# A change to a kernel

A Trainium2 kernel in raw Bass. Each change is traced through the code before it is run; then its result is given, and at the end why.

## The inputs

From the reference program:

~~~python
kernel_name = 'mk_gnn_ffn_d1_gnn_r8_9b589e'
~~~

The reference program's inputs, by name, type and shape:

~~~text
x: float32 [6250, 256]
src: int32 [200000]
dst: int32 [200000]
edge_attr_4: float32 [200000, 4]
edge_attr_8: float32 [200000, 8]
node_vec1: float32 [6250, 1]
L0_gnn_W_sc0: float32 [64, 64]
L0_gnn_W_sc1: float32 [64, 64]
L0_gnn_W_lin1_0: float32 [64, 64]
L0_gnn_W_lin1_1: float32 [64, 64]
L0_gnn_fc_w0: float32 [8, 64]
L0_gnn_fc_w1: float32 [64, 256]
L0_gnn_W_lin2_0: float32 [128, 64]
L0_gnn_W_lin2_1: float32 [128, 64]
L0_ffn_router_w: float32 [8, 256]
L0_ffn_w1: float32 [8, 256, 256]
L0_ffn_b1: float32 [8, 256]
L0_ffn_w2: float32 [8, 256, 256]
L0_ffn_b2: float32 [8, 256]
~~~

## The kernel

This version passes the check below. Parts that the changes do not touch are left out, as marked.

~~~python
from contextlib import ExitStack
import numpy as np
import concourse.bass as bass
from concourse import mybir
F32 = mybir.dt.float32
F32R = mybir.dt.float32r
I32 = mybir.dt.int32
U32 = mybir.dt.uint32
ALU = mybir.AluOpType
ACT = mybir.ActivationFunctionType
AX = mybir.AxisListType
P = 128
N, E = 6250, 200000
MUL, NB, RN = 64, 8, 64
D = 4 * MUL
Y = 2 * D
NT = -(-N // P)
SUBS, QS = 4, 4
WIN = QS * P
GROUP = SUBS * WIN
GT = SUBS * QS
NG = -(-E // GROUP)
BLK = 4
NBLK = -(-NG // BLK)
NGP = NBLK * BLK
EPAD = NGP * GROUP
RANKS = P // SUBS
NE, TOPK = 8, 2
CT = 2
CW = CT * P
NC = -(-NT // CT)
NTP = NC * CT
NPAD = NTP * P
STEP_NODES = CW // BLK
# ... lines 35 to 38 left out
C_S = float(np.float32(np.sin(np.pi / 8.0)))
C_X = float(np.float32(np.cos(np.pi / 8.0)))
INV_M = 1.0 / np.sqrt(MUL)
OUT_SCALE = float(C_X / np.sqrt(2 * MUL) / np.sqrt(16.0) / np.sqrt(RN))
INV_SQRT3 = float(1.0 / np.sqrt(3.0))
HID_SCALE = float(1.0 / np.sqrt(NB))
WINDOW_AT = [2 * (pos % 2) + pos // 2 for pos in range(SUBS)]
# ... lines 46 to 51 left out
DRIFT = 32
JLOW = -DRIFT
JCOLS = 64 + 2 * DRIFT
def since(eng, sem, value):
    if not isinstance(value, int) or value > 0:
        eng.wait_ge(sem, value)
def unrolled(step):
    for g in range(NG):
        step(g // 8, g % 8)
def by_groups(eng, step):
    for i in range(2):
        for s in range(8):
            step(i, s)
    with eng.Fori(2, NG // 8) as i:
        for s in range(8):
            step(i, s)
    for s in range(NG % 8):
        step(NG // 8, s)
class Chain:
    def __init__(self, eng, sem):
        self.eng, self.sem, self.count = eng, sem, 0
    def then(self, ins):
        self.count += 1
        ins.then_inc(self.sem, 1)
        self.eng.wait_ge(self.sem, self.count)
def gnn_moe(nc, x, z, zt, src, dst, dst_nat, firsts, bases, sh, e8, wlin, wsc, fc0, fc1, w_l20, w_l21,
            router_t, w1, b1, w2, b2, out):
    h_table = nc.dram_tensor("h_table", (NT * P, D), F32, kind="Internal").ap()
    xnT_d = nc.dram_tensor("xnT_d", (NC, P, CT, D), F32, kind="Internal").ap()
    y_sums = nc.dram_tensor("y_sums", (NPAD, Y), F32, kind="Internal").ap()
    with ExitStack() as whole:
        def sb(name, shape, dt=F32, ctx=whole):
            return ctx.enter_context(nc.sbuf_tensor(name, shape, dt))
        def semw(name):
            return whole.enter_context(nc.semaphore(name))
        zcol = sb("zcol", [P, NTP])
        ident = sb("ident", [P, P])
        ones = sb("ones", [P, P])
        eps_col = sb("eps_col", [P, 1])
        wl2 = sb("wl2", [P, 2, MUL])
        wsc_s = sb("wsc_s", [P, 2, P])
        router_s = sb("router_s", [P, 2, NE])
        b1_s = sb("b1_s", [P, NE, 2])
        b2_s = sb("b2_s", [NE, D])
        fc0_s = sb("fc0_s", [48, P])
        fc1_s = sb("fc1_s", [P, D])
        riota = sb("riota", [P, RANKS])
        jota = sb("jota", [P, JCOLS])
        eighth = sb("eighth", [P, NE])
        rank = sb("rank", [P, NG * GT])
        ncol = sb("ncol", [P, NG])
        flag = sb("flag", [1, 1], I32)
        src_s = [sb(f"src_s{k}", [P, BLK * GT], I32) for k in range(2)]
        sh_s = [sb(f"sh_s{k}", [P, BLK * GT, 4]) for k in range(2)]
        zrow = sb("zrow", [P, CW])
        e8_s = [sb(f"e8_s{v}", [48, WIN]) for v in range(2)]
        src_in = [semw(f"src_in{k}") for k in range(2)]
        sh_in = [semw(f"sh_in{k}") for k in range(2)]
        e8_in = [semw(f"e8_in{v}") for v in range(2)]
        moe_w_in = semw("moe_w_in")
        xnT_out = semw("xnT_out")
        XNT_STORES = 6
        zrow_in = semw("zrow_in")
        def load_src(sp, b, half):
            sp.dma_start(src_s[half][:, :], src[bass.ds(b, 1), :, :].rearrange("b p t -> (b p) t")).then_inc(src_in[half], 16)
        def load_sh(sp, b, half):
            sp.dma_start(sh_s[half][:, :, :].rearrange("p t c -> p (t c)"), sh[bass.ds(b, 1), :, :].rearrange("b p t -> (b p) t")).then_inc(sh_in[half], 16)
        def load_z(sp, c):
            sp.dma_start(zrow[:, :], z[:, bass.ds(c * CW, CW)].to_broadcast((P, CW))).then_inc(zrow_in, 16)
        def load_e8(sp, g, v):
            for h in range(2):
                sp.dma_start(e8_s[v][32 * h:32 * h + 2 * NB, :], e8[bass.ds(g, 1), h, :, :].rearrange("g f e -> (g f) e")).then_inc(e8_in[v], 16)
        with ExitStack() as cx, ExitStack() as c1:
            X_all = sb("X_all", [P, NT, D], ctx=cx)
            def s1(name, shape, dt=F32):
                return sb(name, shape, dt, c1)
            def sem(name):
                return c1.enter_context(nc.semaphore(name))
            LOADS = [(0, 3), (3, 7), (7, 14), (14, 21), (21, 28), (28, 35), (35, 42), (42, 49)]
            PAIRS = NC
            st = s1("st", [P, NT, 6])
            mv = s1("mv", [P, NT, 2])
            rz = s1("rz", [P, NT])
            std = s1("std", [P, NT])
            wlin_s = s1("wlin_s", [P, 2, P])
            xn = [s1(f"xn{u}", [P, CT, D]) for u in range(3)]
# ... lines 138 to 146 stand in the diff
            ncol_i = s1("ncol_i", [P, NG], I32)
            nodes = s1("nodes", [P, 1])
            off = s1("off", [P, NG])
            bad = s1("bad", [P, 8])
            tps = [c1.enter_context(nc.psum_tensor(f"tps{u}", [P, CT, D], F32)) for u in range(2)]
            lin_ps = [c1.enter_context(nc.psum_tensor(f"lin_ps{u}", [P, CT, D], F32)) for u in range(2)]
# ... lines 153 to 159 stand in the diff
                sem("xn_ready"), sem("tr_ready"), sem("xnT_ready"), sem("lin_ready"), sem("h_ready"))
            h_out = [sem(f"h_out{u}") for u in range(4)]
            bad_ready, bad_ps = sem("bad_ready"), sem("bad_ps")
            def pair_tiles(p):
                return min(CT, NT - CT * p)
            def load_of(t):
                return next(c for c, (a, b) in enumerate(LOADS) if a <= t < b)
            with nc.Block() as block:
                @block.sync
# ... lines 169 to 184 stand in the diff
                                load_sh(sp, k, k)
                                load_e8(sp, k, k)
                            load_z(sp, 0)
                    for u in range(4):
                        sp.wait_ge(h_out[u], 16 * len(range(u, PAIRS, 4)))
                @block.gpsimd
                def _(pool):
                    xt = x.rearrange("(t p) d -> p t d", p=P)
                    for c, (a, b) in enumerate(LOADS[:3]):
                        pool.dma_start(X_all[:, a:b, :], xt[:, a:b, :]).then_inc(x_in[c], 16)
                    chain = Chain(pool, pool_step)
                    chain.then(pool.memset(ident[:, :], 0.0))
                    pool.memset(ones[:, :], 1.0)
# ... lines 198 to 242 stand in the diff
                    act.dma_start(wlin_s[:, :, :], wlin).then_inc(w_in, 16)
                    act.dma_start(wsc_s[:, :, :], wsc).then_inc(wl_in, 16)
                    act.dma_start(wl2[:, 0, :], w_l20).then_inc(wl_in, 16)
                    for h in range(2):
                        act.dma_start(wl2[(1 - h) * MUL:(2 - h) * MUL, 1, :], w_l21[h * MUL:(h + 1) * MUL, :]).then_inc(wl_in, 16)
                    act.wait_ge(w_in, 16)
                    act.mul(wlin_s[:, :, :], wlin_s[:, :, :], float(INV_M)).then_inc(w_scaled, 1)
                    act.wait_ge(const_ready, 1)
                    def deviation(c):
                        a, b = LOADS[c]
                        act.wait_ge(var_ready, c + 1)
                        act.activation(std[:, a:b], mv[:, a:b, 1], ACT.Sqrt, bias=eps_col[:, 0:1]).then_inc(std_ready, 1)
                    def h_of(p):
                        u, n = p % 4, pair_tiles(p)
                        act.wait_ge(lin_ready, p + 1)
                        since(act, h_out[u], 16 * (p // 4))
                        act.copy(hrow[u][:, 0:n, :], lin_ps[p % 2][:, 0:n, :]).then_inc(h_ready, 1)
                    deviation(0)
                    done = 1
                    for p in range(PAIRS):
                        n = pair_tiles(p)
                        while done < len(LOADS) and done <= load_of(CT * p + n - 1) + 1:
                            deviation(done)
                            done += 1
                        act.wait_ge(tr_ready, p + 1)
                        act.copy(X_all[:, CT * p:CT * p + n, :], tps[p % 2][:, 0:n, :]).then_inc(xnT_ready, 1)
                        if p > 0:
                            h_of(p - 1)
                        if p == 6:
                            act.dma_start(router_s[:, :, :], router_t).then_inc(wl_in, 16)
                            act.dma_start(b1_s[:, :, :], b1).then_inc(wl_in, 16)
                            act.dma_start(b2_s[:, :], b2).then_inc(wl_in, 16)
                            for h in range(2):
                                act.dma_start(fc0_s[32 * h:32 * h + 2 * NB, :], fc0).then_inc(wl_in, 16)
                            for h in range(2):
                                act.dma_start(fc1_s[h * RN:(h + 1) * RN, :], fc1).then_inc(wl_in, 16)
                        if p == 14:
                            act.wait_ge(wl_in, 16 * 11)
                            act.mul(wsc_s[:, :, :], wsc_s[:, :, :], float(INV_M * C_S))
                            act.mul(wl2[0:MUL, 0, :], wl2[0:MUL, 0, :], OUT_SCALE)
                            act.mul(wl2[MUL:P, 0, :], wl2[MUL:P, 0, :], OUT_SCALE * INV_SQRT3)
                            act.mul(wl2[:, 1, :], wl2[:, 1, :], OUT_SCALE)
                    h_of(PAIRS - 1)
                @block.tensor
                def _(pe):
                    pe.wait_ge(pool_const, 1)
                    pe.wait_ge(w_scaled, 1)
                    def lin(p):
                        pe.wait_ge(xnT_ready, p + 1)
                        since(pe, h_ready, p - 1)
                        for t in range(pair_tiles(p)):
                            for b in range(2):
                                last = pe.matmul(lin_ps[p % 2][:, t, b * P:(b + 1) * P], X_all[:, CT * p + t, b * P:(b + 1) * P], wlin_s[:, b, :], start=True, stop=True)
                        last.then_inc(lin_ready, 1)
                    for p in range(PAIRS):
                        pe.wait_ge(xn_ready, p + 1)
                        since(pe, xnT_ready, p - 1)
                        for t in range(pair_tiles(p)):
                            for b in range(2):
                                last = pe.transpose(tps[p % 2][:, t, b * P:(b + 1) * P], xn[p % 3][:, t, b * P:(b + 1) * P], ident[:, :])
                        last.then_inc(tr_ready, 1)
                        if p > 0:
                            lin(p - 1)
                        if p == PAIRS // 2:
                            pe.wait_ge(bad_ready, 1)
                            pe.matmul(flag_ps[0:1, 0:1], bad[:, 4:5], ones[:, 0:1], start=True, stop=True).then_inc(bad_ps, 1)
                    lin(PAIRS - 1)
                @block.vector
                def _(dve):
                    chain = Chain(dve, dve_step)
                    dve.memset(eps_col[:, :], EPS).then_inc(const_ready, 1)
                    def stats(c):
                        dve.wait_ge(x_in[c], 16)
                        for t in range(*LOADS[c]):
                            last = dve.bn_stats(st[:, t, :], X_all[:, t, :])
                        last.then_inc(bn_done, 1)
                        dve.wait_ge(bn_done, c + 1)
# ... lines 320 to 325 stand in the diff
                        if c + 1 < len(LOADS):
                            stats(c + 1)
                        dve.wait_ge(std_ready, c + 1)
                        chain.then(dve.reciprocal(rz[:, a:b], std[:, a:b]))
                        chain.then(dve.tensor_tensor(rz[:, a:b], rz[:, a:b], zcol[:, a:b], ALU.mult))
                        for t in range(a, b):
                            p = t // CT
                            if t % CT == 0:
                                since(dve, tr_ready, p - 2)
# ... lines 335 to 340 stand in the diff
            def s2(name, shape, dt=F32):
                return sb(name, shape, dt, c2)
            def sem(name):
                return c2.enter_context(nc.semaphore(name))
            w1_hi = s2("w1_hi", [P, NE, 2, D], F32R)
            w1_lo = s2("w1_lo", [P, NE, 2, D], F32R)
            w2_s = s2("w2_s", [P, NE, 2, D])
            xnT = s2("xnT", [P, CT, D])
            hid = [s2(f"hid{v}", [P, 2, WIN]) for v in range(2)]
            xs = [s2(f"xs{v}", [P, QS, SUBS, D]) for v in range(2)]
            mid = [s2(f"mid{q}", [P, SUBS, Y]) for q in range(QS)]
            eq = s2("eq", [P, GT, RANKS])
            sel = [s2(f"sel{v}", [P, GT, 4, RANKS]) for v in range(2)]
            part = [s2(f"part{k}", [P, Y]) for k in range(8)]
            S = s2("S", [P, S_COLS])
            yT = s2("yT", [P, 4, CW])
            X = [s2(f"X{k}", [P, CT, D]) for k in range(2)]
            X_last = s2("X_last", [P, 1, D])
            tn = s2("tn", [P, CT, D])
            tnT = s2("tnT", [P, 2, CW])
            t_hi = [s2(f"t_hi{k}", [P, 2, CW], F32R) for k in range(2)]
            t_lo = [s2(f"t_lo{k}", [P, 2, CW], F32R) for k in range(2)]
            g_s = [s2(f"g_s{k}", [P, 2, CW]) for k in range(2)]
            st2 = s2("st2", [P, CT, 6])
            mv2 = s2("mv2", [P, CT, 2])
            std2 = s2("std2", [P, CT])
            rstd2 = s2("rstd2", [P, CT])
            rest, prob = s2("rest", [P, CT, NE]), s2("prob", [P, CT, NE])
            pick = [s2(f"pick{n}", [P, CT, NE]) for n in range(2)]
            top = [s2(f"top{n}", [P, CT]) for n in range(3)]
            comb = [s2(f"comb{k}", [P, CT, NE]) for k in range(2)]
            combT = s2("combT", [NE, CW])
            before = s2("before", [P, P])
            dcol_i = s2("dcol_i", [P, 1], I32)
            dcol = s2("dcol", [P, 1])
            first = s2("first", [P, 2])
            row_s = [s2(f"row_s{k}", [P, 1], U32) for k in range(2)]
            w_ps = [c2.enter_context(nc.psum_tensor(f"w_ps{k}", [P, 2, 2, D], F32)) for k in range(2)]
            y_ps = c2.enter_context(nc.psum_tensor("y_ps", [P, Y], F32))
            pair = c2.enter_context(nc.psum_tensor("pair", [P, 2, 512], F32))
            misc = pair[:, 0, :]
            h_ps = pair[:, 1, :].rearrange("p (m n) -> p m n", m=2)
            e_ps = c2.enter_context(nc.psum_tensor("e_ps", [P, CT, D], F32))
            pool_went_on, dve_went_on, g_went_on = sem("pool_went_on"), sem("dve_went_on"), sem("g_went_on")
            xs_in = [[sem(f"xs_in{v}{q}") for q in range(QS)] for v in range(2)]
            hid_mm, silu_done, w_mm, eq_done, sel_done, mid_done, y_mm, part_done = (
                sem("hid_mm"), sem("silu_done"), sem("w_mm"), sem("eq_done"), sem("sel_done"), sem("mid_done"), sem("y_mm"), sem("part_done"))
            S_done, yT_mm, yT_taken, o_mm, o_taken = sem("S_done"), sem("yT_mm"), sem("yT_taken"), sem("o_mm"), sem("o_taken")
            X_in = [sem(f"X_in{k}") for k in range(2)]
            X_last_in, xnT_in = sem("X_last_in"), sem("xnT_in")
            bn2, var2, std_done, norm_step, tn_done, X_done = sem("bn2"), sem("var2"), sem("std_done"), sem("norm_step"), sem("tn_done"), sem("X_done")
            tnT_mm, tnT_taken, logit_mm, shift_step, shifted, powered, top_step, comb_done = (
                sem("tnT_mm"), sem("tnT_taken"), sem("logit_mm"), sem("shift_step"), sem("shifted"), sem("powered"), sem("top_step"), sem("comb_done"))
            combT_mm, combT_taken, bias_mm, bias_added = sem("combT_mm"), sem("combT_taken"), sem("bias_mm"), sem("bias_added")
            up_mm, gelu_done, down_mm, acc_done = sem("up_mm"), sem("gelu_done"), sem("down_mm"), sem("acc_done")
            out_done = [sem(f"out_done{k}") for k in range(2)]
            out_last = sem("out_last")
            stage_in = [sem(f"stage_in{k}") for k in range(2)]
            w_masked, w_hi_done, w_lo_done = sem("w_masked"), sem("w_hi_done"), sem("w_lo_done")
            t_masked, t_hi_done, t_lo_done = sem("t_masked"), sem("t_hi_done"), sem("t_lo_done")
            g_const, g_zero, g_cleared, g_in, g_src, g_gather, g_old, g_put = (
                sem("g_const"), sem("g_zero"), sem("g_cleared"), sem("g_in"), sem("g_src"), sem("g_gather"), sem("g_old"), sem("g_put"))
            g_hid, g_silu, g_w, g_sel, g_row, g_sum, g_new, g_dve, g_y_in, g_out = (
                sem("g_hid"), sem("g_silu"), sem("g_w"), sem("g_sel"), sem("g_row"), sem("g_sum"), sem("g_new"), sem("g_dve"), sem("g_y_in"), sem("g_out"))
            LASTC = NC - 1
            TOP_STEPS = 17
            def tiles_of(c):
                return NT - CT * LASTC if isinstance(c, int) and c == LASTC else CT
            def x_tile(c, k):
                return X_last if isinstance(c, int) and c == LASTC else X[k]
            def reached(c):
                if isinstance(c, int):
                    return [d for d in REACH if 0 <= BLK * c + d < NG]
                return list(REACH)
            def yT_mms(pe, c, k, half, sources):
                n, begun = 0, False
                for ub in (2 * half, 2 * half + 1):
                    to = misc[:, (ub % 2) * CW:(ub % 2 + 1) * CW]
                    for slot, a, b, at in sources:
                        last = pe.matmul(to[:, a:b], part[slot][:, ub * P:(ub + 1) * P], at, start=not begun, stop=True, skip_group_check=True)
# ... lines 421 to 460 left out
            def w_upper(e):
                return part[7][:, :].rearrange("p (b n) -> p b n", b=2) if e % 2 else X[1][:, :, :]
# ... lines 463 to 469 left out
            def mask_w1(dve, e):
# ... lines 471 to 474 left out
                dve.tensor_tensor(w1_lo[:, e, :, :], g_s[e % 2][:, :, :], w_upper(e), ALU.subtract).then_inc(w_lo_done, 1)
# ... lines 476 to 481 left out
            def mask_t(dve, c, k, n):
# ... lines 483 to 485 left out
                dve.tensor_tensor(t_lo[k][:, :, 0:n], tnT[:, :, 0:n], tn[:, :, 0:n], ALU.subtract).then_inc(t_lo_done, 1)
# ... lines 487 to 497 left out
            def residuals(dve, c, xb, tiles):
                dve.tensor_tensor(xb[:, 0:tiles, :], misc[:, 0:tiles * D].rearrange("p (t d) -> p t d", t=tiles), xb[:, 0:tiles, :], ALU.add).then_inc(o_taken, 1)
# ... lines 500 to 504 left out
                dve.sem_inc(dve_went_on, 1)
# ... lines 506 to 508 left out
            def norms(dve, c, xb, tiles):
                dve.reciprocal(rstd2[:, 0:tiles], std2[:, 0:tiles]).then_inc(norm_step, 1)
                dve.wait_ge(norm_step, c + 1)
                for t in range(tiles):
                    last = dve.tensor_scalar(tn[:, t, :], xb[:, t, :], mv2[:, t, 0:1], rstd2[:, t:t + 1], ALU.subtract, ALU.mult)
                last.then_inc(tn_done, 1)
                dve.wait_ge(tn_done, c + 1)
                dve.tensor_tensor(xb[:, 0:tiles, :], xb[:, 0:tiles, :], tn[:, 0:tiles, :], ALU.add).then_inc(X_done, 1)
            def shifts(dve, c, tiles):
                logit = misc[:, 0:tiles * NE].rearrange("p (t e) -> p t e", e=NE)
                dve.tensor_reduce(top[0][:, 0:tiles], logit, AX.X, ALU.max).then_inc(shift_step, 1)
                dve.wait_ge(shift_step, c + 1)
                dve.tensor_tensor(rest[:, 0:tiles, :], logit, top[0][:, 0:tiles, None].to_broadcast((P, tiles, NE)), ALU.subtract).then_inc(shifted, 1)
            def choose(dve, c, k, tiles):
# ... lines 523 to 527 left out
                def wide(col):
                    return col[:, 0:tiles, None].to_broadcast((P, tiles, NE))
                index = eighth[:, None, :].to_broadcast((P, tiles, NE))
                pr, re = prob[:, 0:tiles, :], rest[:, 0:tiles, :]
                t0, t1, t2 = (col[:, 0:tiles] for col in top)
                step(dve.tensor_reduce(t0, pr, AX.X, ALU.add))
                step(dve.reciprocal(t0, t0))
                step(dve.tensor_tensor(pr, pr, wide(top[0]), ALU.mult))
                left = pr
                for n in range(TOPK):
                    pk = pick[n][:, 0:tiles, :]
                    step(dve.tensor_reduce(top[n][:, 0:tiles], left, AX.X, ALU.max))
                    step(dve.tensor_tensor(pk, left, wide(top[n]), ALU.is_equal))
                    step(dve.tensor_tensor(pk, pk, index, ALU.mult))
                    step(dve.tensor_reduce(t2, pk, AX.X, ALU.max))
                    step(dve.tensor_tensor(pk, index, wide(top[2]), ALU.is_equal))
                    if n == 0:
                        step(dve.scalar_tensor_tensor(re, pk, -2.0, pr, ALU.mult, ALU.add))
                        left = re
                dve.tensor_tensor(pick[0][:, 0:tiles, :], pick[0][:, 0:tiles, :], pick[1][:, 0:tiles, :], ALU.add)
                step(dve.tensor_tensor(t2, t0, t1, ALU.add))
                dve.tensor_tensor(pick[0][:, 0:tiles, :], pick[0][:, 0:tiles, :], pr, ALU.mult)
                step(dve.tensor_scalar(t2, t2, 1e-12, None, ALU.max))
                step(dve.reciprocal(t2, t2))
                dve.tensor_tensor(comb[k][:, 0:tiles, :], pick[0][:, 0:tiles, :], wide(top[2]), ALU.mult).then_inc(comb_done, 1)
            def bias_add(dve, c, xb, tiles):
                dve.tensor_tensor(xb[:, 0:tiles, :], misc[:, 0:tiles * D].rearrange("p (t d) -> p t d", t=tiles), xb[:, 0:tiles, :], ALU.add).then_inc(bias_added, 1)
            def accumulate(dve, c, k, e, xb, tiles):
                for t in range(tiles):
                    last = dve.scalar_tensor_tensor(xb[:, t, :], e_ps[:, t, :], comb[k][:, t, e:e + 1], xb[:, t, :], ALU.mult, ALU.add)
                last.then_inc(acc_done, 1)
            def products(dve, w, x_rows, m):
# ... lines 560 to 563 left out
                dve.tensor_tensor(mk[:, :, 0:8:7, :], wk[:, :, 0:2, :], x_rows[:, :, None, 0:MUL].to_broadcast((P, n, 2, MUL)), ALU.mult)
                dve.tensor_tensor(mk[:, :, 1:4, :], wk[:, :, 2, None, :].to_broadcast((P, n, 3, MUL)), vec, ALU.mult)
                return dve.tensor_tensor(mk[:, :, 4:7, :], wk[:, :, 3, None, :].to_broadcast((P, n, 3, MUL)), vec, ALU.mult)
            def segment(pe, c, acc, lhs, m, first):
                to = acc.rearrange("p (b u) -> p b u", u=MUL)
                if c == 0:
                    return pe.matmul(to[:, 0:8:2, :], lhs, m[:, 0:D], start=first, stop=False, skip_group_check=True)
                moving = m[:, D:Y].rearrange("p (b u) -> p b u", u=MUL)[:, c - 1:4:4 - c, :]
                return pe.matmul(to[:, 1:2 * c + 2:2 * c, :], lhs, moving, start=False, stop=False, skip_group_check=True)
# ... lines 573 to 579 left out
            with nc.Block() as block:
                @block.sync
                def _(sp):
                    bad = sp.value_load(flag[0:1, 0:1], min_val=0, max_val=1)
                    with sp.If(bad == 0):
                        xt = x.rearrange("(t p) d -> p t d", p=P)
                        ot = out.rearrange("(t p) d -> p t d", p=P)
                        def load_chunk(c, k, j):
                            if isinstance(c, int) and c == LASTC:
                                sp.dma_start(X_last[:, :, :], xt[:, CT * c:NT, :]).then_inc(X_last_in, 16)
                            else:
# ... lines 591 to 594 left out
                                sp.dma_start(X[k][:, :, :], xt[:, bass.ds(CT * c, CT), :]).then_inc(X_in[k], 16)
                            since(sp, o_mm, c)
                            sp.dma_start(xnT[:, :, :], xnT_d[bass.ds(c, 1), :, :, :].rearrange("c p t f -> p (c t) f")).then_inc(xnT_in, 16)
                        def store_chunk(c, k):
# ... lines 599 to 601 left out
                            else:
                                sp.dma_start(ot[:, bass.ds(CT * c, CT), :], X[k][:, :, :]).then_inc(out_done[k], 16)
                        def step(i, s):
# ... lines 605 to 622 left out
                            if not isinstance(g, int) or g + 2 < NG:
# ... lines 624 to 634 left out
                    with sp.Else():
# ... lines 636 to 643 left out
                        with sp.Fori(0, NBLK) as b:
                            for col in range(BLK * GT):
                                r, q, pos = col // GT, col % GT // SUBS, col % SUBS
                                par, h, n = pos // 2, pos % 2, b * (BLK * GT) + col
                                sp.dma_start(e8_s[0][0:NB, 0:P], e8[bass.ds(b * BLK + r, 1), h, par * NB:(par + 1) * NB, q * P:(q + 1) * P].rearrange("g f e -> (g f) e")).then_inc(g_in, 16)
                                with nc.allow_non_contiguous_dma(reason="one value a partition"):
                                    sp.dma_start(src_s[0][:, 0:1], src[bass.ds(b, 1), :, col:col + 1].rearrange("b p t -> (b p) t")).then_inc(g_src, 16)
                                    sp.dma_start(dcol_i[:, :], dst[:, bass.ds(n, 1)]).then_inc(g_src, 16)
                                sp.dma_start(sh_s[0][:, 0, :], sh[bass.ds(b, 1), :, col * 4:col * 4 + 4].rearrange("b p t -> (b p) t")).then_inc(g_src, 16)
                                sp.wait_ge(g_put, 16 * (n + 1))
                                sp.sem_inc(g_went_on, 1)
                        with sp.Fori(0, NC) as c:
                            for t in range(CT):
                                sp.dma_start(part[t][:, :], y_sums[bass.ds((CT * c + t) * P, P), :]).then_inc(g_y_in, 16)
                            sp.dma_start(X[0][:, :, :], x.rearrange("(t p) d -> p t d", p=P)[:, bass.ds(CT * c, CT), :]).then_inc(g_y_in, 16)
                            sp.dma_start(xnT[:, :, :], xnT_d[bass.ds(c, 1), :, :, :].rearrange("c p t f -> p (c t) f")).then_inc(g_y_in, 16)
                            sp.wait_ge(acc_done, NE * c + NE)
                            sp.dma_start(out.rearrange("(t p) d -> p t d", p=P)[:, bass.ds(CT * c, CT), :], X[0][:, :, :]).then_inc(g_out, 16)
                            sp.wait_ge(g_out, 16 * c + 16)
                            sp.sem_inc(g_went_on, 1)
                @block.gpsimd
                def _(pool):
                    def hold(sem, value):
                        pool.wait_ge(sem, value)
                        pool.sem_inc(pool_went_on, 1)
                    bad = pool.value_load(flag[0:1, 0:1], min_val=0, max_val=1)
                    with pool.If(bad == 0):
                        def step(i, s):
# ... lines 672 to 674 left out
                            for q in range(QS):
                                if not isinstance(g, int) or g >= 2:
                                    hold(mid_done, 4 * g + q - 7)
                                for pos in range(SUBS):
                                    if isinstance(g, int) and g * GROUP + WINDOW_AT[pos] * WIN >= E:
                                        continue
                                    pool.indirect_dma_start(xs[v][:, q, pos, :], None, h_table,
                                                            bass.IndirectOffsetOnAxis(ap=src_s[half][:, r * GT + q * SUBS + pos:r * GT + q * SUBS + pos + 1], axis=0)
                                                            ).then_inc(xs_in[v][q], 16)
                        by_groups(pool, step)
                    with pool.Else():
                        pool.affine_select(out=before[:, :], in_=ones[:, :], compare_op=ALU.is_gt, fill=0.0,
                                           base=0, pattern=[[-1, P]], channel_multiplier=1).then_inc(g_const, 1)
                        with pool.Fori(0, NGP * GT) as s:
# ... lines 689 to 698 left out
                        pool.wait_ge(g_put, 16 * NGP * GT)
                @block.scalar
                def _(act):
                    bad = act.value_load(flag[0:1, 0:1], min_val=0, max_val=1)
                    with act.If(bad == 0):
# ... lines 704 to 741 left out
                        def step(i, s):
                            g, b, r, half = 8 * i + s, 2 * i + s // 4, s % 4, s // 4
                            cm, _, es = experts(i, s)
                            more = not isinstance(g, int) or g + 1 < NG
# ... lines 746 to 773 left out
                        take_part(NG - 1, (NG - 1) % 8, NBLK - 1, (NG - 1) % 4)
# ... lines 775 to 796 left out
                    with act.Else():
# ... lines 798 to 800 left out
                        with act.Fori(0, NGP * GT) as s:
# ... lines 802 to 821 left out
                def _(pe):
                    bad = pe.value_load(flag[0:1, 0:1], min_val=0, max_val=1)
                    with pe.If(bad == 0):
# ... lines 825 to 839 left out
                        def sum_up(g, v, q):
# ... lines 841 to 843 left out
                            for c in range(4):
                                for pos in range(SUBS):
                                    last = segment(pe, c, y_ps[pos * RANKS:(pos + 1) * RANKS, :], sel[v][:, q * SUBS + pos, c, :], mid[q][:, pos, :], q == 0)
                            last.then_inc(y_mm, 1)
                        def to_yT(c, k, half):
                            pe.wait_ge(part_done, BLK * c + 5 if not isinstance(c, int) else min(NG, BLK * c + 5))
# ... lines 850 to 885 left out
                        def step(i, s):
                            g, v, b, r, half = 8 * i + s, s % 2, 2 * i + s // 4, s % 4, s // 4
                            cm, km, es = experts(i, s)
                            more = not isinstance(g, int) or g + 1 < NG
                            kA, cA = 1 - half, b - 1
                            second_layer(g, v, 0)
                            if not isinstance(g, int) or g > 0:
                                sum_up(g - 1, 1 - v, QS - 1)
# ... lines 894 to 939 left out
                        sum_up(NG - 1, (NG - 1) % 2, QS - 1)
# ... lines 941 to 980 left out
                    with pe.Else():
# ... lines 982 to 984 left out
                        with pe.Fori(0, NGP * GT) as s:
# ... lines 986 to 1021 left out
                def _(dve):
                    bad = dve.value_load(flag[0:1, 0:1], min_val=0, max_val=1)
                    with dve.If(bad == 0):
                        def compare(g):
                            since(dve, sel_done, 4 * g)
                            dve.tensor_tensor(eq[:, :, :], riota[:, None, :].to_broadcast((P, GT, RANKS)),
                                              rank[:, bass.ds(g * GT, GT)][:, :, None].to_broadcast((P, GT, RANKS)), ALU.is_equal).then_inc(eq_done, 1)
                        def select(g, v, half, r, i, q):
# ... lines 1030 to 1034 left out
                            at = r * GT + q * SUBS
                            dve.tensor_tensor(sel[v][:, q * SUBS:(q + 1) * SUBS, :, :], eq[:, q * SUBS:(q + 1) * SUBS, None, :].to_broadcast((P, SUBS, 4, RANKS)),
                                              sh_s[half][:, at:at + SUBS, :, None].to_broadcast((P, SUBS, 4, RANKS)), ALU.mult).then_inc(sel_done, 1)
                        def messages(g, v, k, q):
                            dve.wait_ge(w_mm, 4 * g + q + 1)
                            full = not isinstance(g, int) or g < NG - 1
                            dve.wait_ge(xs_in[v][q], 64 * k + 64 if full else 64 * k + 16 * len([p for p in range(SUBS) if g * GROUP + WINDOW_AT[p] * WIN < E]))
                            since(dve, y_mm, 4 * g + q - 3)
                            products(dve, w_ps[q % 2][:, :, :, :].rearrange("p a h n -> p (a h) n"), xs[v][:, q, :, :], mid[q][:, :, :]).then_inc(mid_done, 1)
                        def place(c):
                            since(dve, yT_mm, 2 * c)
                            dve.wait_ge(zrow_in, 16 * c + 16)
                            for d in reached(c):
                                a, b = REACH[d]
                                lo = a - STEP_NODES * d - JLOW
                                last = dve.scalar_tensor_tensor(S[:, S_AT[d]:S_AT[d] + b - a], jota[:, lo:lo + b - a], ncol[:, bass.ds(BLK * c + d, 1)],
                                                                zrow[:, a:b], ALU.is_equal, ALU.mult)
# ... lines 1052 to 1146 left out
                    with dve.Else():
# ... lines 1148 to 1151 left out
                        with dve.Fori(0, NGP * GT) as s:
# ... lines 1153 to 1157 left out
                            dve.tensor_scalar(S[:, 0:P], dcol[:, 0:1].to_broadcast((P, P)), 1.0, None, ALU.mult).then_inc(g_sel, 1)
                            dve.tensor_scalar(row_s[0][:, :], dcol[:, :], 1.0, None, ALU.mult).then_inc(g_row, 1)
# ... lines 1160 to 1162 left out
                            for c in range(4):
                                last = dve.tensor_scalar(sel[0][:, c, :, :], same.rearrange("p (a r) -> p a r", a=4), sh_s[0][:, 0, c:c + 1], None, ALU.mult)
                            last.then_inc(g_sel, 1)
                            step(3, dve.scalar_tensor_tensor(S[:, 2 * P:3 * P], same, 1.0, before[:, :], ALU.mult, ALU.mult, accum_out=first[:, 0:1]))
                            step(4, dve.tensor_scalar(first[:, 1:2], first[:, 0:1], SKIP, dcol[:, 0:1], ALU.mult, ALU.add))
# ... lines 1168 to 1173 left out
                            dve.tensor_tensor(part[0][:, :], part[1][:, :], y_ps[:, :], ALU.add).then_inc(g_new, 1)
                        with dve.Fori(0, NC) as c:
                            for t in range(CT):
                                last = dve.tensor_scalar(S[:, t * P:(t + 1) * P], ident[:, :], zcol[:, bass.ds(CT * c + t, 1)], None, ALU.mult)
# ... lines 1178 to 1180 left out
                            residuals(dve, c, X[0], CT)
                            dve.wait_ge(std_done, c + 1)
                            norms(dve, c, X[0], CT)
# ... lines 1184 to 1191 left out
                            bias_add(dve, c, X[0], CT)
                            dve.wait_ge(bias_added, c + 1)
                            for e in range(NE):
# ... lines 1195 to 1197 left out
                                accumulate(dve, c, 0, e, X[0], CT)
def kernel(x, src, dst, edge_attr_4, edge_attr_8, node_vec1, L0_gnn_W_sc0, L0_gnn_W_sc1, L0_gnn_W_lin1_0,
# ... lines 1200 to 1209 left out
    def by_tile(a):
        a = np.asarray(a)
        a = a.reshape((NGP, SUBS, P, QS) + a.shape[1:])[:, WINDOW_AT]
# ... lines 1213 to 1223 left out
    dst_pad = padded(dst, EPAD, N - 1)
    dst_nat = padded(dst_pad[:NG * GROUP], EPAD + GROUP, NPAD)
    dst_nat[NG * GROUP] = N - 1
    starts = dst_nat[:NG * GROUP + WIN:WIN]
    here = starts[:-1].reshape(NG, SUBS)
    in_place = here[:, WINDOW_AT]
    e8 = padded(edge_attr_8, EPAD).reshape(NGP, 2, 2, P, QS, NB)
    w_sc = [on_diagonal(L0_gnn_W_sc0, L0_gnn_W_sc1), on_diagonal(L0_gnn_W_sc1, L0_gnn_W_sc1)]
    w_lin = [on_diagonal(L0_gnn_W_lin1_0, L0_gnn_W_lin1_1), on_diagonal(L0_gnn_W_lin1_1, L0_gnn_W_lin1_1)]
    arrays = {
# ... lines 1234 to 1237 left out
        "dst": np.moveaxis(by_tile(dst_pad), 1, 0).reshape(P, NGP * GT),
        "dst_nat": dst_nat,
        "firsts": np.stack([here, starts[1:].reshape(NG, SUBS)], axis=1),
        "bases": np.concatenate([in_place.reshape(SUBS, NG), in_place.T]),
# ... lines 1242 to 1261 left out
~~~

## The check

Each version is built for the chip and then run in the instruction-level simulator with its race detector on. The run must end, and the outputs must be finite and agree with the reference within bounds. A version can fail by a data race, a semaphore race, a deadlock, NaN or inf, wrong values, a read of memory that it has not written, or a refusal by the build. The simulator fills memory that was never written with NaN and refuses most reads of bytes that still belong to an earlier tile.

## Change 1, to the kernel above

~~~diff
--- before.py
+++ after.py
@@ -138,9 +138,7 @@
             hrow = [s1(f"hrow{u}", [P, CT, D]) for u in range(4)]
             dst_a = s1("dst_a", [NG, GROUP + 1], I32)
             dst_i = s1("dst_i", [P, NG * GT], I32)
-            dst_f = s1("dst_f", [NG, GROUP + 1])
             diff = s1("diff", [NG, GROUP])
-            base_bf = s1("base_bf", [P, NG, SUBS])
             base_i = s1("base_i", [NG, 2, SUBS], I32)
             base_f = s1("base_f", [NG, 2, SUBS])
             base_b = s1("base_b", [P, NG, SUBS], I32)
@@ -153,7 +151,7 @@
             flag_ps = c1.enter_context(nc.psum_tensor("flag_ps", [P, 512], F32))
             x_in = [sem(f"x_in{c}") for c in range(len(LOADS))]
             w_in, wl_in, z_in, dst_in, base_in = sem("w_in"), sem("wl_in"), sem("z_in"), sem("dst_in"), sem("base_in")
-            pool_const, pool_step, check_step = sem("pool_const"), sem("pool_step"), sem("check_step")
+            pool_const, pool_step, check_const = sem("pool_const"), sem("pool_step"), sem("check_const")
             dve_step, bn_done, var_ready, std_ready = sem("dve_step"), sem("bn_done"), sem("var_ready"), sem("std_ready")
             const_ready, w_scaled = sem("const_ready"), sem("w_scaled")
             xn_ready, tr_ready, xnT_ready, lin_ready, h_ready = (
@@ -169,16 +167,17 @@
                 def _(sp):
                     sp.dma_start(dst_a[:, :], bass.AP(dst_nat.tensor, 0, [[GROUP, NG], [1, GROUP + 1]])).then_inc(dst_in, 16)
                     sp.dma_start(base_i[:, :, :], firsts).then_inc(dst_in, 16)
-                    sp.dma_start(dst_i[:, :], dst[:, 0:NG * GT]).then_inc(base_in, 16)
-                    sp.dma_start(base_b[:, :, :].rearrange("p g j -> p (g j)"),
-                                 bases.rearrange("j g -> (j g)")[None, 0:NG * SUBS].to_broadcast((P, NG * SUBS))).then_inc(base_in, 16)
-                    for j in range(SUBS):
-                        sp.dma_start(ncol_i[j * RANKS:(j + 1) * RANKS, :],
-                                     bases[SUBS + j:SUBS + j + 1, :].to_broadcast((RANKS, NG))).then_inc(base_in, 16)
                     for p in range(PAIRS):
                         u, n = p % 4, pair_tiles(p)
                         sp.wait_ge(h_ready, p + 1)
                         sp.dma_start(h_table.rearrange("(t p) d -> p t d", p=P)[:, CT * p:CT * p + n, :], hrow[u][:, 0:n, :]).then_inc(h_out[u], 16)
+                        if p == PAIRS // 3:
+                            sp.dma_start(dst_i[:, :], dst[:, 0:NG * GT]).then_inc(base_in, 16)
+                            sp.dma_start(base_b[:, :, :].rearrange("p g j -> p (g j)"),
+                                         bases.rearrange("j g -> (j g)")[None, 0:NG * SUBS].to_broadcast((P, NG * SUBS))).then_inc(base_in, 16)
+                            for j in range(SUBS):
+                                sp.dma_start(ncol_i[j * RANKS:(j + 1) * RANKS, :],
+                                             bases[SUBS + j:SUBS + j + 1, :].to_broadcast((RANKS, NG))).then_inc(base_in, 16)
                         if p == PAIRS // 2:
                             for k in range(2):
                                 load_src(sp, k, k)
@@ -198,45 +197,17 @@
                     chain.then(pool.affine_select(out=ident[:, :], in_=ident[:, :], compare_op=ALU.not_equal, fill=1.0,
                                                   base=0, pattern=[[-1, P]], channel_multiplier=1))
                     pool.sem_inc(pool_const, 1)
+                    chain.then(pool.iota(nodes[:, :], [[1, 1]], base=0, channel_multiplier=STEP_NODES, allow_small_or_imprecise_dtypes=True))
+                    pool.memset(bad[:, :], 0.0).then_inc(check_const, 1)
                     for c, (a, b) in enumerate(LOADS):
                         if c >= 3:
                             pool.dma_start(X_all[:, a:b, :], xt[:, a:b, :]).then_inc(x_in[c], 16)
                     chain.then(pool.iota(riota[:, :], [[1, RANKS]], base=0, channel_multiplier=0, allow_small_or_imprecise_dtypes=True))
                     chain.then(pool.iota(jota[:, :], [[1, JCOLS]], base=JLOW, channel_multiplier=0, allow_small_or_imprecise_dtypes=True))
                     chain.then(pool.iota(eighth[:, :], [[-1, NE]], base=NE, channel_multiplier=0, allow_small_or_imprecise_dtypes=True))
-                    chain.then(pool.iota(nodes[:, :], [[1, 1]], base=0, channel_multiplier=STEP_NODES, allow_small_or_imprecise_dtypes=True))
                     for j in range(SUBS):
                         chain.then(pool.iota(off[j * RANKS:(j + 1) * RANKS, :], [[-STEP_NODES, NG]], base=0, channel_multiplier=1,
                                              allow_small_or_imprecise_dtypes=True))
-                    chain.then(pool.memset(bad[:, :], 0.0))
-                    pool.wait_ge(dst_in, 16 * 2)
-                    pool.tensor_copy(base_f[:, :, :], base_i[:, :, :])
-                    chain.then(pool.tensor_copy(dst_f[:, :], dst_a[:, :]))
-                    chain.then(pool.tensor_tensor(diff[:, :], dst_f[:, 1:GROUP + 1], dst_f[:, 0:GROUP], ALU.subtract))
-                    chain.then(pool.tensor_scalar(diff[:, :], diff[:, :], 0.0, None, ALU.is_lt))
-                    n = GROUP // 2
-                    while n > 1:
-                        chain.then(pool.tensor_tensor(diff[:, 0:n], diff[:, 0:n], diff[:, n:2 * n], ALU.add))
-                        n //= 2
-                    chain.then(pool.tensor_tensor(bad[0:NG, 0:1], diff[:, 0:1], diff[:, 1:2], ALU.add))
-                    chain.then(pool.tensor_tensor(bad[0:NG, 2:3], base_f[:, 0, 0:1], nodes[0:NG, :], ALU.subtract))
-                    chain.then(pool.tensor_tensor(diff[:, 0:SUBS], base_f[:, 1, :], base_f[:, 0, :], ALU.subtract))
-                    chain.then(pool.tensor_scalar(diff[:, 0:SUBS], diff[:, 0:SUBS], float(RANKS - 1), None, ALU.is_gt))
-                    chain.then(pool.tensor_tensor(diff[:, 0:2], diff[:, 0:2], diff[:, 2:4], ALU.add))
-                    chain.then(pool.tensor_tensor(bad[0:NG, 1:2], diff[:, 0:1], diff[:, 1:2], ALU.add))
-                    chain.then(pool.tensor_scalar(bad[:, 3:4], bad[:, 2:3], float(DRIFT - 1), None, ALU.is_gt))
-                    chain.then(pool.tensor_scalar(bad[:, 5:6], bad[:, 2:3], float(-DRIFT), None, ALU.is_lt))
-                    chain.then(pool.tensor_tensor(bad[:, 0:1], bad[:, 0:1], bad[:, 1:2], ALU.add))
-                    chain.then(pool.tensor_tensor(bad[:, 3:4], bad[:, 3:4], bad[:, 5:6], ALU.add))
-                    pool.tensor_tensor(bad[:, 4:5], bad[:, 0:1], bad[:, 3:4], ALU.add).then_inc(bad_ready, 1)
-                    pool.wait_ge(base_in, 16 * 6)
-                    chain.then(pool.tensor_copy(base_bf[:, :, :], base_b[:, :, :]))
-                    chain.then(pool.tensor_copy(rank[:, :], dst_i[:, :]))
-                    for q in range(QS):
-                        to = rank[:, :].rearrange("p (g q j) -> p g q j", q=QS, j=SUBS)[:, :, q, :]
-                        pool.tensor_tensor(to, to, base_bf[:, :, :], ALU.subtract)
-                    chain.then(pool.tensor_copy(ncol[:, :], ncol_i[:, :]))
-                    pool.tensor_tensor(ncol[:, :], ncol[:, :], off[:, :], ALU.add)
                 @block.scalar
                 def _(act):
                     act.dma_start(zcol[:, :], zt).then_inc(z_in, 16)
@@ -320,6 +291,20 @@
                         for t in range(*LOADS[c]):
                             last = dve.bn_aggr(mv[:, t, :], st[:, t, :])
                         last.then_inc(var_ready, 1)
+                    dve.wait_ge(check_const, 1)
+                    dve.wait_ge(dst_in, 16 * 2)
+                    dve.tensor_copy(base_f[:, :, :], base_i[:, :, :])
+                    chain.then(dve.scalar_tensor_tensor(diff[:, :], dst_a[:, 1:GROUP + 1], 1.0, dst_a[:, 0:GROUP], ALU.mult, ALU.is_lt,
+                                                        accum_out=bad[0:NG, 0:1]))
+                    dve.tensor_tensor(bad[0:NG, 2:3], base_f[:, 0, 0:1], nodes[0:NG, :], ALU.subtract)
+                    chain.then(dve.tensor_tensor(diff[:, 0:SUBS], base_f[:, 1, :], base_f[:, 0, :], ALU.subtract))
+                    chain.then(dve.tensor_reduce(bad[0:NG, 1:2], diff[:, 0:SUBS], AX.X, ALU.max))
+                    dve.tensor_scalar(bad[:, 1:2], bad[:, 1:2], float(RANKS - 1), None, ALU.is_gt)
+                    dve.tensor_scalar(bad[:, 3:4], bad[:, 2:3], float(DRIFT - 1), None, ALU.is_gt)
+                    chain.then(dve.tensor_scalar(bad[:, 5:6], bad[:, 2:3], float(-DRIFT), None, ALU.is_lt))
+                    dve.tensor_tensor(bad[:, 0:1], bad[:, 0:1], bad[:, 1:2], ALU.add)
+                    chain.then(dve.tensor_tensor(bad[:, 3:4], bad[:, 3:4], bad[:, 5:6], ALU.add))
+                    dve.tensor_tensor(bad[:, 4:5], bad[:, 0:1], bad[:, 3:4], ALU.add).then_inc(bad_ready, 1)
                     stats(0)
                     dve.wait_ge(z_in, 16)
                     for c, (a, b) in enumerate(LOADS):
@@ -335,6 +320,10 @@
                             last = dve.tensor_scalar(xn[p % 3][:, t % CT, :], X_all[:, t, :], mv[:, t, 0:1], rz[:, t:t + 1], ALU.subtract, ALU.mult)
                             if t % CT == pair_tiles(p) - 1:
                                 last.then_inc(xn_ready, 1)
+                    dve.wait_ge(base_in, 16 * 6)
+                    dve.tensor_tensor(rank[:, :].rearrange("p (g q j) -> p g q j", q=QS, j=SUBS), dst_i[:, :].rearrange("p (g q j) -> p g q j", q=QS, j=SUBS),
+                                      base_b[:, :, None, :].to_broadcast((P, NG, QS, SUBS)), ALU.subtract)
+                    dve.tensor_tensor(ncol[:, :], ncol_i[:, :], off[:, :], ALU.add)
                     dve.wait_ge(bad_ps, 1)
                     dve.tensor_scalar(flag[:, :], flag_ps[0:1, 0:1], 0.0, None, ALU.is_gt)
         with ExitStack() as c2:
~~~

### Trace

1. The hunks in order.
 - Allocations: `dst_f` and `base_bf` go; `dst_a`, `diff`, `base_i`, `base_f`, `base_b`, `ncol_i` and `off` stay.
 - Semaphores: `check_step` becomes `check_const`.
 - Sync: the six `base_in` loads move from the head of the queue to after the store of pair `PAIRS // 3` = 8.
 - GpSimd: the iota of `nodes` and the memset of `bad` move before the later X loads, and the memset increments `check_const`. All of the check, plus the `rank` and `ncol` arithmetic, leaves this queue.
 - Vector, head: the sortedness, base and drift checks are added before `stats(0)`, ending in `bad_ready`.
 - Vector, tail: `rank` and `ncol` are made after the normalisation loop, behind `base_in`.

2. Sizes. GROUP = 4 * 512 = 2048, NG = ceil(200000 / 2048) = 98, NT = 49, PAIRS = 25. `diff` is [98, 2048] and `dst_a` is [98, 2049]. Removing `dst_f` (8196 bytes a partition) and `base_bf` (1568 bytes) only frees space, so no space sum is needed. Both names occurred only in removed lines, and `check_step` has no printed user.

3. Does Vector read `nodes` and `bad` after they are written? `chain.then(pool.iota(nodes...))` waits on its own completion, and then `pool.memset(bad[:, :], 0.0).then_inc(check_const, 1)` signals when the memset completes. `dve.wait_ge(check_const, 1)` therefore covers both buffers. `dst_in` has two DMAs, and the wait is for 32, the full count. These inputs are ordered.

4. The first checking operation is `scalar_tensor_tensor(diff, dst_a[:, 1:], 1.0, dst_a[:, 0:GROUP], mult, is_lt, accum_out=bad[0:NG, 0:1])`. It forms dst[i+1] < dst[i], which is 1 where order is broken. Is the accumulator a sum? The fallback path uses the same builder with `accum_out=first[:, 0:1]` as a count of earlier equal rows, so an add is what the kernel relies on there. The int32 inputs are converted to fp32. Node numbers stay near 6400, below 2^24, hence exact. The Trainium skill's page on DVE scalar operands says accumulator reads reject int32 tensors; here `diff` and `bad` are both fp32. Both SBUF inputs start at partition 0, in the same quadrant.

5. Same-engine dependencies in the check. The skill's VectorE page says the DRAIN does not make a read after a write safe without a semaphore.
 - `base_f` is written by an operation without an increment, followed by a chained one. The Vector queue is strict FIFO, and the wait on the later completion precedes the read of `base_f`.
 - `bad[0:NG, 2:3]` is written before the chained subtract into `diff[:, 0:4]`; that subtract and the chained reduce both precede the threshold operations.
 - The reduce writes `bad[0:NG, 1:2]` and is awaited before the in-place `is_gt`.
 - Columns 1, 3 and 5 are then written, and the last of these is chained.
 - Column 0 is added unchained, column 3 is added chained, and the final sum into column 4 comes after that wait.
 Each read has an intervening wait.

6. Do the check's values agree? Previously the four spans above 31 were counted; now the maximum is compared with 31. Either is positive in the same cases. Partitions 98 to 127 of column 1 are zero from the memset, so 0 > 31 gives 0. The flag is only tested for > 0, and the meaning survives.

7. Can the queues block each other? Vector needs the early GpSimd memset and two initial sync DMAs. PE waits for `bad_ready` at p = 12, which Vector gives before `stats(0)`. Sync issues the six base loads after `h_ready` reaches 9, and Vector asks for `base_in` 96 only after finishing all 25 pairs of `xn`. Its loop needs nothing from `base_in`. The six DMAs are `dst_i`, `base_b` and four of `ncol_i`: 6 * 16 = 96. No cycle appears.

8. `rank`: the new single subtract uses a view (P, 98, 4, 4) of `rank` and `dst_i`, with `base_b[:, :, None, :]` broadcast over q. Element (g, q, j) subtracts base (g, j), as the old q loop did. It has three free dimensions, like the `sel` multiply in `select`. `dst_i` and `base_b` arrive under `base_in`. Only the later block reads `rank`, and it already depended on the block boundary for this buffer.

9. `ncol`: `dve.tensor_tensor(ncol[:, :], ncol_i[:, :], off[:, :], ALU.add)`. `ncol_i` is covered by `base_in`. Who writes `off`? GpSimd does, in `for j in range(SUBS): chain.then(pool.iota(off[j * RANKS:(j + 1) * RANKS, :], ...))`. These iotas are now last on that queue. Their increments go to `pool_step`, and only GpSimd waits on it. Before the change the reader was GpSimd itself, behind those chained waits; the move to Vector left them behind.

10. Does some other wait carry the order transitively? Vector's waits by source:
 - `check_const` is given by the `bad` memset, which stands before the `off` iotas, so it says nothing about them.
 - `x_in[c]` for c from 3 to 7 comes from DMAs issued from GpSimd before `riota`, `jota`, `eighth` and `off`. Their completion proves only that the queue reached those earlier points.
 - `z_in` comes from DMA on the scalar queue; `std_ready` comes from ScalarE, which itself waits for `var_ready` and `const_ready`, both from Vector.
 - `tr_ready` comes from PE, whose only GpSimd wait is `pool_const`, given before even the `nodes` iota.
 - `base_in` comes from sync DMAs gated by `h_ready` from ScalarE.
 - `bn_done` and `dve_step` are Vector's own; `bad_ps` stands after the add.
 No edge leads from any of the four `off` iotas to the add.

11. How wide is the gap in time? The add follows 25 pairs, while the iotas are small and queued early, so the data will very likely be in place and the values right. Yet the engines run unsynchronised except through semaphores, as the skill's overview states, and an access pair without such a path is unordered whatever the timing. The closing block boundary comes after both accesses and cannot order one before the other.

12. Remaining places: `riota`, `jota` and `eighth` are also written by GpSimd in this block, but their printed readers are in the later block. `flag` keeps its old `bad_ps` guard. Only `off` crosses engines unguarded.

13. Weighing: the value checks, counts and shapes hold, and no hang is expected. The fault is Vector's read of `off` against GpSimd's iota writes, unordered on every schedule. The race detector should report it before any output is compared.

Verdict before the run: it fails with a data race (chance of passing: 6 in 100).

### Result

The version failed with a data race.

~~~text
RaceCondition: Single-core race (core 0)
READ(off) without proper synchronization with prior op WRITE(off) which is Pool instruction #22, but this READ is only synchronized with Pool instructions through #13.
Prior Instruction I-150 :  PL Iota wait:S[pool_step]>=6 out=[dt.float32@off_set:[[98, 32], [1, 98]]] pattern=[[-64, 98]] base=0 channel_multiplier=1  update:S[pool_step]++1
Current Instruction I-865 : DVE TensorTensor out=[dt.float32@ncol_set:[[98, 128], [1, 98]]] in=[dt.int32@ncol_i_set:[[98, 128], [1, 98]], dt.float32@off_set:[[98, 128], [1, 98]]] op=AluOpType.add 
~~~

## Trying a fix

Step 9 found it. I-150 is the first `off` iota, Pool #22, and I-865 the Vector add into `ncol`, ordered only through Pool #13. I-150's `pool_step` wait is 6; four `off` increments follow, so the repair makes Vector wait for 6 + SUBS = 10.

~~~diff
--- before.py
+++ after.py
@@ -324,4 +324,5 @@
                     dve.tensor_tensor(rank[:, :].rearrange("p (g q j) -> p g q j", q=QS, j=SUBS), dst_i[:, :].rearrange("p (g q j) -> p g q j", q=QS, j=SUBS),
                                       base_b[:, :, None, :].to_broadcast((P, NG, QS, SUBS)), ALU.subtract)
+                    dve.wait_ge(pool_step, 6 + SUBS)
                     dve.tensor_tensor(ncol[:, :], ncol_i[:, :], off[:, :], ALU.add)
                     dve.wait_ge(bad_ps, 1)
~~~

The wait needs all ten chained increments, so each of the four `off` writes is complete before the add. The count is the risk: above 10 would hang, below 10 would leave a race. No chained operation follows the loop, so no uncounted increment exists. The Pool queue waits for nothing from Vector, so no cycle arises. Values of the moved check, compared only after the race, remain a small risk. Chance of passing: 91 in 100.

The patched version passed the check.

The run confirms that waiting for `pool_step` at 10 orders all four `off` writes before the add; the patched version was not run on a chip. It cures the fault, keeps the whole change, and adds only one wait on the Vector queue. The literal 6 must be recounted if a chained operation is added ahead of the loop. By the printed code, another repair would be to move the `off` loop ahead of the memset of `bad`, so that the existing wait on `check_const` covers its four writes; that was not run.

## Why change 1 failed

The deciding rule is that engines are ordered only by semaphores; it comes from the Trainium skill's architecture page. Before the change, reader and writer shared the GpSimd queue, and `chain.then` had waited for every iota before the add. A chip has the same missing order: a late iota would give wrong `ncol` values. How often that would happen is not run.

The trace in hindsight. The verdict of the trace was right. Steps 9 and 10 decided it, and both hold. The list in step 10 leaves out `dst_in`, which comes from sync DMAs that wait on nothing, and `x_in[0]` to `x_in[2]`, whose DMAs GpSimd issues before any iota; neither adds the missing order.

The patched version passes with the check arithmetic, the accumulator, the int32 operands, the four-dimensional broadcast and the moved loads unchanged. That settles the doubts of steps 5, 7 and 8 for the simulator, on the inputs of the check; no run tested those hunks one at a time.

Step 12 rests partly on left-out lines for later readers of `riota`, `jota` and `eighth`.

To carry over. When an operation moves to another engine, list every operand with its writer, and find for each write by another engine an order from its completion to the moved operation, by a semaphore wait, a path of waits through other engines, or a block boundary; the waits of a private chain semaphore on the old engine do not move with it.
